# A change to a kernel

A Trainium2 kernel in raw Bass. Each change is traced through the code before it is run; then its result is given, and at the end why.

## The inputs

From the reference program:

~~~python
kernel_name = 'mk_decoder_postln_d2_seqx_r4_f53d2a'
~~~

The reference program's inputs, by name, type and shape:

~~~text
x: float32 [16, 128, 512]
ctx_2048: float32 [16, 128, 512]
pos_BxS2: int32 [16, 128]
itok_BxS_4096_4607: int32 [16, 128]
mask_BxS2_bk0: bool [16, 128]
L0_attn_A_log: float32 [512, 16]
L0_attn_x_proj_w: float32 [32, 512]
L0_attn_x_proj_b: float32 [32]
L0_attn_dt_proj_w: float32 [512, 512]
L0_attn_dt_proj_b: float32 [512]
L0_attn_out_proj_w: float32 [512, 512]
L0_attn_out_proj_b: float32 [512]
L0_xattn_Wq: float32 [2048, 512]
L0_xattn_Wk: float32 [512, 512]
L0_xattn_Wv: float32 [512, 512]
L0_xattn_Wo: float32 [512, 2048]
L0_xattn_q_norm_w: float32 [128]
L0_xattn_k_norm_w: float32 [128]
L0_ffn_W_g: float32 [2048, 512]
L0_ffn_W_u: float32 [2048, 512]
L0_ffn_W_d: float32 [512, 2048]
L1_attn_Wq: float32 [512, 512]
L1_attn_Wk: float32 [128, 512]
L1_attn_Wv: float32 [128, 512]
L1_attn_Wo: float32 [512, 512]
L1_xattn_norm_w: float32 [512]
L1_xattn_wq: float32 [512, 512]
L1_xattn_wk: float32 [512, 512]
L1_xattn_wv: float32 [512, 512]
L1_xattn_wo: float32 [512, 512]
L1_xattn_wg: float32 [512, 512]
L1_ffn_gate_w: float32 [64, 512]
L1_ffn_mask_up_w: float32 [8, 512, 8]
L1_ffn_gate_proj_w: float32 [8, 352, 512]
L1_ffn_up_proj_w: float32 [8, 352, 512]
L1_ffn_down_proj_w: float32 [8, 512, 352]
L1_ffn_inv_map: int32 [8, 8]
~~~

## The kernel

This version passes the check below. Parts that the changes do not touch are left out, as marked.

~~~python
import concourse.bass as bass
from concourse import mybir
from contextlib import ExitStack
F32 = mybir.dt.float32
BF16 = mybir.dt.bfloat16
I32 = mybir.dt.int32
U8 = mybir.dt.uint8
ALU = mybir.AluOpType
ACT = mybir.ActivationFunctionType
AX = mybir.AxisListType
P = 128
SEQS = 16
D = 512
KB = D // P
ROUND = 12582912.0
class Frame:
    def __init__(self, nc, stack):
        self.nc, self.stack = nc, stack
        free = sorted(nc.free_semaphores)
        lasting, even = 4, 54
# ... lines 21 to 27 stand in the diff
        self.identb = self.sb("identb", [P, P], BF16)
        self.neghalf = self.sb("neghalf", [P, 32], F32)
    def sb(self, name, shape, dt, stack=None):
        return (stack or self.stack).enter_context(self.nc.sbuf_tensor(name, shape, dt))
    def ps(self, name, shape, dt, stack):
        return stack.enter_context(self.nc.psum_tensor(name, shape, dt))
    def sem(self, name):
        return self.sem_stack.enter_context(self.nc.semaphore(name, next(self.numbers)))
    def clear_bank(self, b):
        self.sem_stack.close()
        self.numbers = iter(self.banks[b])
        with self.nc.Block() as block:
            @block.gpsimd
            def _(pool):
                pool.sem_clear(range(self.banks[b][0], self.banks[b][-1] + 1))
class Count:
    def __init__(self, frame, name, per=1):
        self.sem, self.per = frame.sem(name), per
    def at(self, s, n=None):
        return s * self.per + (self.per if n is None else n)
class WeightLoader:
    def __init__(self, fr, st, tag, width=2048, buffers=2, stage=None):
        self.fr = fr
        self.WIDTH, self.N = width, buffers
        self.stage = stage or [fr.sb(f"{tag}_wstage{j}", [P, self.WIDTH], F32, st)[:, :] for j in range(buffers)]
        self.loaded = [fr.sem(f"{tag}_wloaded{j}") for j in range(buffers)]
        self.high_done = fr.sem(f"{tag}_whigh")
        self.chunks = []
    def add(self, dram, high, low, func=ACT.Copy):
# ... lines 57 to 60 left out
    def sync(self, sp, low_done, first=0, last=None):
        for c, (src, _, low, _) in list(enumerate(self.chunks))[first:last]:
            if c >= self.N:
                sp.wait_ge(self.high_done, c - self.N + 1)
                sp.wait_ge(low_done, c - self.N + 1)
            sp.dma_start(self.stage[c % self.N][:, 0:src.shape[1]], src).then_inc(self.loaded[c % self.N], 16)
    def scalar(self, act, first=0, last=None):
        for c, (src, high, _, func) in list(enumerate(self.chunks))[first:last]:
# ... lines 69 to 73 left out
        for c, (src, high, low, _) in list(enumerate(self.chunks))[first:last]:
# ... lines 75 to 80 left out
def setup(fr, c_ident):
    nc = fr.nc
    loaded, made = fr.sem("setup_loaded"), fr.sem("setup_made")
    with nc.Block() as block:
        @block.sync
        def _(sp):
# ... lines 87 to 89 left out
        def _(dve):
# ... lines 91 to 93 left out
class LayerNorm:
    STEPS = 5
    def __init__(self, fr, st, tag, eps=1e-5, r=None):
        self.fr, self.eps = fr, eps
        self.r = fr.sb(f"{tag}_ln_r", [P, D], F32, st) if r is None else r
        self.stats = fr.sb(f"{tag}_ln_stats", [P, 6], F32, st)
        self.mv = fr.sb(f"{tag}_ln_mv", [P, 2], F32, st)
        self.ve = fr.sb(f"{tag}_ln_ve", [P, 1], F32, st)
        self.rstd = fr.sb(f"{tag}_ln_rstd", [P, 1], F32, st)
        self.steps = Count(fr, f"{tag}_ln_steps", self.STEPS)
        self.power = Count(fr, f"{tag}_ln_power")
        self.passed = fr.sem(f"{tag}_ln_passed")
    def vector(self, dve, s, branch, branch_free, factor=None):
        X, c = self.fr.X[:, s, :], self.steps
# ... lines 108 to 132 left out
class QuarterNorm:
    QS = SEQS // 4
    def __init__(self, fr, st, tag, eps=1e-5):
        self.fr, self.eps = fr, eps
        self.stats = fr.sb(f"{tag}_qn_stats", [P, self.QS, 6], F32, st)
        self.mv = fr.sb(f"{tag}_qn_mv", [P, self.QS, 2], F32, st)
        self.ve = fr.sb(f"{tag}_qn_ve", [P, self.QS], F32, st)
        self.rstd = fr.sb(f"{tag}_qn_rstd", [P, self.QS], F32, st)
        self.stat = Count(fr, f"{tag}_qn_stat", self.QS)
        self.aggr = Count(fr, f"{tag}_qn_aggr", 2)
        self.power = Count(fr, f"{tag}_qn_power")
        self.normed = Count(fr, f"{tag}_qn_normed", self.QS)
        self.passed = fr.sem(f"{tag}_qn_passed")
# ... lines 146 to 167 left out
class Quantizer:
    def __init__(self, fr, st, tag, least=None):
        self.fr, self.least = fr, least
        self.amax = fr.sb(f"{tag}_q_amax", [P, 1], F32, st)
        self.s = fr.sb(f"{tag}_q_s", [P, 1], F32, st)
        self.r = fr.sb(f"{tag}_q_r", [P, 1], F32, st)
        self.t = fr.sb(f"{tag}_q_t", [P, D], F32, st)
        self.q = fr.sb(f"{tag}_q_int", [P, D], BF16, st)
        self.steps = Count(fr, f"{tag}_q_steps", 6)
    def vector(self, dve, s, y, inverse):
# ... lines 178 to 187 left out
        dve.tensor_scalar(self.t[:, :], self.t[:, :], -128.0, ROUND, ALU.max, ALU.add).then_inc(c.sem, 1)
    def scalar(self, act, s):
        act.wait_ge(self.steps.sem, self.steps.at(s, 5))
        act.activation(self.q[:, :], self.t[:, :], ACT.Copy, bias=-ROUND).then_inc(self.steps.sem, 1)
def stage_ffn(fr, w_g, w_u, w_d, *next_weights):
# ... lines 193 to 196 left out
    TW = QS * P
    CW, BUFS = 1024, 5
    with ExitStack() as st:
# ... lines 200 to 211 left out
        invw = [fr.sb(f"f_invw{j}", [P, P], F32, st) for j in range(2)]
        invb = [fr.sb(f"f_invb{j}", [P, TW], F32, st) for j in range(2)]
# ... lines 214 to 219 left out
        ps_g = [fr.ps(f"f_psg{j}", [P, TW], F32, st) for j in range(2)]
# ... lines 221 to 227 stand in the diff
        power = Count(fr, "f_pow")
        y_ready = Count(fr, "f_y")
        inv_wide = Count(fr, "f_invwide")
        inv_turned = Count(fr, "f_invturned")
        inv_ready = Count(fr, "f_invready")
# ... lines 233 to 239 left out
        high = Count(fr, "f_high", HB)
# ... lines 241 to 246 stand in the diff
                chunks.append((src[:, a:a + CW], dst[:, :, :, :].rearrange("p b k n -> p (b k n)")[:, a:a + CW]))
# ... lines 248 to 250 left out
        def ahead(q, b, at):
# ... lines 252 to 257 left out
        def _(sp):
            for c, (src, _) in enumerate(chunks):
                if c >= BUFS:
                    sp.wait_ge(signed, c - BUFS + 1)
                sp.dma_start(wstage[c % BUFS], src).then_inc(w_loaded[c % BUFS], 16)
            sp.wait_ge(signed, len(chunks))
            at = 0
            for src in next_weights:
                sp.dma_start(fr.ahead[:, at:at + src.shape[1]], src).then_inc(fr.ahead_loaded, 16)
                at += src.shape[1]
        @block.gpsimd
        def _(pool):
# ... lines 270 to 292 left out
        def _(dve):
# ... lines 294 to 312 left out
            def widen(s):
                j = s % 2
                dve.wait_ge(qz[j].steps.sem, qz[j].steps.at(s // 2, 3))
                if s >= 2:
                    dve.wait_ge(inv_turned.sem, inv_turned.at(s - 2))
                dve.tensor_copy(invw[j][:, :], inv[:, s:s + 1].broadcast_to([P, P])).then_inc(inv_wide.sem, 1)
            def gate_scale(q, b):
                dve.wait_ge(g_done.sem, g_done.at(q, b + 1))
                if b == 0:
                    dve.wait_ge(inv_ready.sem, inv_ready.at(QS * q + QS - 1))
# ... lines 323 to 325 left out
                dve.tensor_tensor(gs[b % 2][:, :], ps_g[b % 2][:, :], invb[q % 2][:, :], ALU.mult).then_inc(scaled.sem, 1)
# ... lines 327 to 332 left out
                dve.tensor_tensor(prod[b % 2][:, :], ps_u[b % 2][:, :], silu[b % 2][:, :], ALU.mult).then_inc(prod_done.sem, 1)
# ... lines 334 to 339 stand in the diff
                normal(s)
# ... lines 341 to 344 left out
            for q in range(TQ):
                for b in range(HB):
# ... lines 347 to 351 left out
                    for at, step in ((-1, statistics), (0, normal), (1, quantize), (1, widen)):
                        s = ahead(q, b, at)
# ... lines 354 to 359 left out
                    if q and b in (4, 8, 12):
# ... lines 361 to 366 stand in the diff
                ln.vector_end(dve, s)
        @block.scalar
        def _(act):
# ... lines 370 to 382 left out
            def copy_inverse(s):
                act.wait_ge(inv_turned.sem, inv_turned.at(s))
# ... lines 385 to 391 stand in the diff
                if n >= 2:
                    act.wait_ge(prod_done.sem, n - 1)
                act.activation(silu[b % 2][:, :], gs[b % 2][:, :], ACT.Silu).then_inc(silu_done.sem, 1)
            def high_part(q, b):
                act.wait_ge(prod_done.sem, prod_done.at(q, b + 1))
# ... lines 397 to 402 stand in the diff
                copy_inverse(s)
                for c in ((0, 1), (2,), (3, 4), (5, 6))[s]:
                    sign(c)
            for q in range(TQ):
                for b in range(HB):
# ... lines 408 to 415 left out
                    for at, step in ((2, integers), (5, copy_q), (5, copy_inverse)):
# ... lines 417 to 422 stand in the diff
            def turn_q(s):
# ... lines 424 to 429 left out
                mm.then_inc(q_turned.sem, 1)
# ... lines 431 to 437 stand in the diff
# ... lines 438 to 463 left out
            def up_rows(b, s):
# ... lines 465 to 467 left out
                for w, out in ((sg, ps_g), (su, ps_u)):
                    for k in range(KB):
# ... lines 470 to 475 stand in the diff
                for b in range(2):
                    up_rows(b, s)
            for q in range(TQ):
                for b in range(HB):
# ... lines 480 to 483 left out
# ... lines 484 to 489 stand in the diff
def stage_moe(fr, w_router, w_sections, inv_map, expert_id, part_mask, out, scale_dram):
    nc = fr.nc
    G, E = 8, 64
    GE = E // G
    IB = 3
    I = IB * P
    R = 2 * 4 * GE
    M = 2 * R
    S = len(SECTIONS)
# ... lines 499 to 501 left out
    TW = T // TQ
# ... lines 503 to 505 left out
    RING = 4
    with ExitStack() as st:
# ... lines 508 to 526 left out
        top = fr.sb("m_top", [P, SEQS, 8], F32, st)
# ... lines 528 to 530 left out
        scale = [fr.sb(f"m_scale{j}", [P, TW], F32, st) for j in range(RING)]
# ... lines 532 to 540 left out
        bank = [fr.ps(f"m_bank{j}", [P, 512], F32, st) for j in range(8)]
# ... lines 542 to 621 left out
        def _(sp):
# ... lines 623 to 626 left out
            def next_weights(c):
# ... lines 628 to 1092 left out
def stage_xattn(fr, positions, freqs, norms, ctxT, wq, wk, wv, wo):
    nc = fr.nc
    HD, KV, GH = 128, 4, 4
# ... lines 1096 to 1139 left out
        top = fr.sb("a_top", [P, GH], F32, st)
        shift = fr.sb("a_shift", [P, GH], F32, st)
# ... lines 1142 to 1147 left out
        ps_t = [fr.ps(f"a_pst{j}", [P, 512], F32, st) for j in range(2)]
        ps_v = fr.ps("a_psv", [P, 512], F32, st)
        ps_o = fr.ps("a_pso", [P, 512], F32, st)
        wl = WeightLoader(fr, st, "a", 1024, 3, wstage)
        wlow = fr.sem("a_wlow")
        for src, h, l in ((wk, wkh[:, :, :].rearrange("p k n -> p (k n)"), wkl[:, :, :].rearrange("p k n -> p (k n)")),
                          (wq, wqh[:, :, :, :].rearrange("p g k n -> p (g k n)"), wql[:, :, :, :].rearrange("p g k n -> p (g k n)")),
                          (wv, wvh[:, :, :].rearrange("p k n -> p (k n)"), wvl[:, :, :].rearrange("p k n -> p (k n)"))):
# ... lines 1156 to 1186 left out
        topped = Count(fr, "a_topped", 4)
        shifted = Count(fr, "a_shifted", 4)
# ... lines 1189 to 1200 left out
        def turns(turn, eng):
            turn(0, 0, start=0)
            turn(1, 1, start=1)
            with eng.Fori(1, SEQS // 2 - 1) as i:
                turn(2 * i, 0)
                turn(2 * i + 1, 1)
            turn(SEQS - 2, 0, last_x=True)
            turn(SEQS - 1, 1, last=True, last_x=True)
# ... lines 1209 to 1227 left out
            def turn(s, p, start=None, last=False, last_x=False):
                for g in range(4):
                    if g == 0 and not last_x:
                        context(s + 2)
                    if start == 0 and g:
                        wl.sync(sp, wlow, first_wo + 2 * g + 1, min(first_wo + 2 * g + 3, nchunks))
                    if g and not last:
                        turn_chunk(s + 1, 2 * g - 2, 1 - p)
                        turn_chunk(s + 1, 2 * g - 1, 1 - p)
# ... lines 1237 to 1319 left out
            def turn(s, p, start=None, last=False, last_x=False):
                for g in range(4):
                    if g and not last:
                        turned_low(s + 1, 2 * g - 2)
                    if not last_x:
                        if g == 0:
                            x_copy(s + 2)
                            angles(s + 2)
                        if g == 2:
                            c_low_part(s + 2, p)
                        if g == 3:
                            tables(s + 2, p)
                    if g == 0 and start is None:
                        ln.gpsimd(pool, s - 2)
                    if g and not last:
                        turned_low(s + 1, 2 * g - 1)
                    if not last:
                        front(s + 1, g, 1 - p)
                    if start == 0:
                        wl.vector(pool, wlow, *wo_part(g))
# ... lines 1340 to 1517 left out
            def turn(s, p, start=None, last=False, last_x=False):
                for g in range(4):
                    maxima(s, g, p)
                    if g:
                        prob_low(s, g - 1)
                    elif start != 0:
                        prob_low(s - 1, 3)
                    if g == 0 and start is None:
                        end(s - 2)
                    normalize(s, g)
                    if g == 0 and not last_x:
                        x_low_part(s + 2, p)
                    if not last:
                        chunk(s + 1, 2 * g, 1 - p)
                    if g:
                        attn_low(s, g - 1)
                    elif start != 0:
                        attn_low(s - 1, 3)
                    if g == 2 and not last_x:
                        bound(s + 2)
                    if not last:
                        chunk(s + 1, 2 * g + 1, 1 - p)
                    if g == 1 and start is None:
                        ln.vector_end(dve, s - 2)
# ... lines 1542 to 1634 left out
            def turn(s, p, start=None, last=False, last_x=False):
                for g in range(4):
                    scores(s, g, p)
                    if g:
                        turn_probs(s, g - 1)
                    elif start != 0:
                        turn_probs(s - 1, 3)
                    if not last:
                        chunk(s + 1, 2 * g, 1 - p)
                    if g:
                        values(s, g - 1, p)
                    elif start != 0:
                        values(s - 1, 3, 1 - p)
                    if g == 0 and not last_x:
                        turn_x(s + 2, p)
                    if not last:
                        chunk(s + 1, 2 * g + 1, 1 - p)
                    if start == 1 and g == 0:
                        pe.wait_ge(wlow, nchunks)
                    if start != 0:
                        if g == 0 and last_x:
                            pe.wait_ge(out_read.sem, out_read.at(s - 2))
                        project(s - 1, g)
# ... lines 1658 to 1668 left out
def late(s, k):
    return not isinstance(s, int) or s >= k
# ... lines 1671 to 1677 left out
    turn(0, 0, first=True)
# ... lines 1679 to 1684 left out
def stage_ssm(fr, x_in, xT, w_dt, b_dt, w_x, b_x, w_out, b_out, a_log, bc_dram):
# ... lines 1686 to 1688 left out
    TW = QS * P
    UNITS = N * QS
    RING, LAG = 8, 5
    with ExitStack() as st:
        wl = WeightLoader(fr, st, "s", 1024, 3)
        wlow = fr.sem("s_wlow")
# ... lines 1695 to 1697 left out
        for src, (h, l) in ((w_dt, wdt), (w_x, wx), (w_out, wout)):
# ... lines 1699 to 1778 left out
        def bank(kind, q, i=0):
# ... lines 1780 to 2073 left out
        def _(pe):
# ... lines 2075 to 2188 left out
class SplitNorm:
    QS = SEQS // 4
    def __init__(self, fr, st, tag, eps=1e-5):
        self.fr, self.eps = fr, eps
        self.stats = fr.sb(f"{tag}_qn_stats", [P, self.QS, 6], F32, st)
        self.mv = fr.sb(f"{tag}_qn_mv", [P, self.QS, 2], F32, st)
        self.ve = fr.sb(f"{tag}_qn_ve", [P, self.QS], F32, st)
        self.rstd = fr.sb(f"{tag}_qn_rstd", [P, self.QS], F32, st)
        self.stat = Count(fr, f"{tag}_qn_stat", self.QS)
        self.aggr = Count(fr, f"{tag}_qn_aggr")
        self.power = Count(fr, f"{tag}_qn_power", 2)
        self.normed = Count(fr, f"{tag}_qn_normed", self.QS)
# ... lines 2201 to 2220 left out
        X = self.fr.X[:, self.QS * q + s, :]
# ... lines 2222 to 2231 left out
def groups_before(s, g):
    if isinstance(s, int):
        return 0 if s < 0 else 4 * SEQS if s >= SEQS else 4 * s + g
# ... lines 2235 to 2243 stand in the diff
        self.kd = [sb(f"{tag}_kd{j}", [P, 2, 4, key_groups, P], BF16, st) for j in range(2)]
        self.v = [sb(f"{tag}_v{j}", [P, key_groups * P], F32, st) for j in range(2)]
# ... lines 2246 to 2252 stand in the diff
        self.pT = sb(f"{tag}_pT", [P, 4 * P], F32, st)
# ... lines 2254 to 2256 left out
        self.ps_s = ps(f"{tag}_pss", [P, 512], F32, st)
        self.ps_v = ps(f"{tag}_psv", [P, 512], F32, st)
        self.diag = Count(fr, f"{tag}_diag")
        self.q_ready = Count(fr, f"{tag}_qready")
# ... lines 2261 to 2267 stand in the diff
        self.high = Count(fr, f"{tag}_high", 4)
# ... lines 2269 to 2272 left out
    def clear(self, pool, j, g):
        b = self.kd[j][:, :, :, :, :].rearrange("p x h c t -> p (x h c t)")
        n = b.shape[1] // 4
        pool.memset(b[:, g * n:(g + 1) * n], 0.0).then_inc(self.diag.sem, 1)
    def scores(self, pe, s, g, p, bias):
# ... lines 2278 to 2289 left out
        else:
            pe.wait_ge(self.other.exps.sem, self.other.exps.at(len(self.other.single) - 1))
# ... lines 2292 to 2294 left out
        mm = three(pe, out[:, :].rearrange("p (h t) -> p h t", h=4), (self.qTh[p][:, g, :], self.qTl[p][:, g, :]),
                   (self.kd[p][:, 0, :, k, :], self.kd[p][:, 1, :, k, :]), False, True)
        mm.then_inc(self.scored.sem, 1)
    def alone(self, s):
        return isinstance(s, int) and s in self.single
    def prob_of(self, s, g):
        return self.second if self.alone(s) and g % 2 else self.prob
    def scores_of(self, s, g):
        return self.other.ps_s if self.alone(s) and g % 2 else self.ps_s
# ... lines 2304 to 2327 left out
    def exponentials(self, act, s, g, p):
        act.wait_ge(self.shifted.sem, self.shifted.at(s, g + 1))
# ... lines 2330 to 2336 left out
        if g == 0 and late(s, 2):
# ... lines 2338 to 2344 stand in the diff
        act.wait_ge(self.turned.sem, self.turned.at(s, g + 1))
        if g or late(s, 1):
            act.wait_ge(self.pv.sem, self.pv.at(s, g) if g else self.pv.at(s - 1))
        if self.alone(s):
            act.activation(self.pT[:, :], self.ps_t[:, :], ACT.Copy).then_inc(self.low.sem, 1)
            act.sem_inc(self.high.sem, 1)
        else:
# ... lines 2352 to 2365 stand in the diff
        dve.wait_ge(self.high.sem, self.high.at(s, g + 1))
        dve.tensor_tensor(self.pTl.rearrange("p h t -> p (h t)"), self.ps_t[:, :],
                          self.pTh.rearrange("p h t -> p (h t)"), ALU.subtract).then_inc(self.low.sem, 1)
    def divide(self, dve, s, p):
# ... lines 2370 to 2372 left out
        dve.reciprocal(self.rtotal[:, :], self.total[p][:, :]).then_inc(self.recip.sem, 1)
        dve.wait_ge(self.recip.sem, self.recip.at(s))
        dve.tensor_tensor(self.o[:, :].rearrange("p (h d) -> p h d", h=16),
                          self.ps_v[:, :].rearrange("p (h d) -> p h d", h=16),
                          self.rtotal[:, :].unsqueeze(2).broadcast_to([P, 16, self.HW]), ALU.mult).then_inc(self.o_ready.sem, 1)
def stage_pair(fr, rope, causal, ctxT, x_q, x_k, x_v, x_o, x_g, norm, mask_row, mask_col):
    nc = fr.nc
    NQ, NK = 512, 128
    LAG = 4
    EPS = 1e-6
    with ExitStack() as st:
# ... lines 2384 to 2401 stand in the diff
        invo = fr.sb("b_invo", [P, 1], F32, st)
# ... lines 2403 to 2408 left out
        km = fr.sb("b_km", [P, NK], F32, st)
# ... lines 2410 to 2416 stand in the diff
        wl = WeightLoader(fr, st, "c", 1024, 5, [W[:, 1024 * j:1024 * (j + 1)] for j in range(5)])
        wlow = fr.sem("c_wlow")
        for n, src in (("k", x_k), ("v", x_v), ("q", x_q), ("g", x_g), ("o", x_o)):
            h, l = (fr.sb(f"c_w{n}{x}", [P, KB, D], BF16, st) for x in "hl")
            weights[n] = (h, l)
            wl.add(src, h[:, :, :].rearrange("p k n -> p (k n)"), l[:, :, :].rearrange("p k n -> p (k n)"))
        nchunks = len(wl.chunks)
# ... lines 2424 to 2442 left out
        gated = fr.sb("c_gated", [P, D], F32, st)
# ... lines 2444 to 2457 stand in the diff
        proj = Count(fr, "b_proj", 2)
# ... lines 2459 to 2493 left out
# ... lines 2494 to 2501 stand in the diff
            with eng.Fori(3, 6) as i:
                turn(2 * i, 0)
                turn(2 * i + 1, 1)
            for t in range(12, SEQS + LAG + 2):
                turn(t, t % 2)
        def weight_chunk(t, g):
            c = 4 * t + g if isinstance(t, int) else -1
            return c if 0 <= c < nchunks else None
        @block.sync
        def _(sp):
            sp.dma_start(qm[:, :], causal).then_inc(loaded, 16)
# ... lines 2513 to 2524 stand in the diff
# ... lines 2525 to 2546 left out
        def _(pool):
            pool.memset(krd[:, :], 0.0).then_inc(core.diag.sem, 1)
# ... lines 2549 to 2551 left out
            pool.wait_ge(core.diag.sem, 1)
# ... lines 2553 to 2575 left out
            def turn(t, p):
                s, m = t, t - LAG
                for g in range(4):
                    if g == 0 and live(s + 1):
                        rotate(s + 1)
                    if g == 2:
                        if live(s - 2):
                            ln.gpsimd(pool, s - 2)
                        if live(m + 2):
                            context_low(m + 2, p)
                    if g == 3:
                        if live(m - 2):
                            mln.gpsimd(pool, m - 2)
                        if live(m + 2):
                            norm_power(m + 2)
                            mask_row_of(m + 2, p)
                    c = weight_chunk(t, g)
                    if c is not None:
                        wl.vector(pool, wlow, c, c + 1)
                    if isinstance(t, int) and t in (0, 1):
                        mcore.clear(pool, t, g)
            turns(turn, pool, -2)
        @block.scalar
        def _(act):
# ... lines 2600 to 2645 left out
            def queries_high(n, j):
                act.wait_ge(mproj.sem, mproj.at(n, 2))
                act.activation(mcore.qTh[j][:, :, :].rearrange("p g t -> p (g t)"), bank[2][:, :], ACT.Copy,
                               scale=PairCore.HW ** -0.5).then_inc(mq_high.sem, 1)
# ... lines 2650 to 2654 left out
            def turn(t, p):
                s, m = t, t - LAG
                o = 1 - p
                for g in range(4):
# ... lines 2659 to 2710 left out
# ... lines 2711 to 2732 stand in the diff
# ... lines 2733 to 2737 left out
            def rotate(k, src, m, r, heads, col, part, j, done, turned):
# ... lines 2739 to 2748 left out
            def scales(k, j):
                dve.wait_ge(qx.steps.sem, qx.steps.at(k, 2))
                if late(k, 2):
                    dve.wait_ge(core.v_ready.sem, core.v_ready.at(k - 2))
                dve.tensor_scalar(sc[j][:, :], sw[:, 0:3], inv[:, j:j + 1], None, ALU.mult).then_inc(scaled.sem, 1)
# ... lines 2754 to 2758 left out
            def values(k, j):
# ... lines 2760 to 2762 left out
                dve.scalar_tensor_tensor(core.vl[j], bank[2][:, NK:2 * NK], sc[j][:, 2:3], core.vh[j],
                                         ALU.mult, ALU.subtract).then_inc(core.v_ready.sem, 1)
# ... lines 2765 to 2831 left out
            def turn(t, p):
                s, m = t, t - LAG
                o = 1 - p
                for g in range(4):
# ... lines 2836 to 2897 left out
                    if g == 2 and live(m + 1):
# ... lines 2899 to 2935 stand in the diff
            turns(turn, dve, 0)
        @block.tensor
        def _(pe):
            def edge(count, n, part=None):
                if isinstance(n, int):
                    wait_of(pe, count, n, part)
            def turn_x(n):
                pe.wait_ge(qx.steps.sem, qx.steps.at(n))
                wait_of(pe, core.k_ready, n - 1)
                out = bank[2][:, 0:256].bitcast(BF16)
                for k in range(KB):
# ... lines 2947 to 2954 stand in the diff
                for k in range(KB):
# ... lines 2956 to 2963 stand in the diff
# ... lines 2964 to 2967 left out
            def turn_query(n):
                pe.wait_ge(q_rot.sem, q_rot.at(n))
                wait_of(pe, o_low, n - LAG - 2)
# ... lines 2971 to 2974 left out
            def turn_key(n):
                pe.wait_ge(k_rot.sem, k_rot.at(n))
                pe.wait_ge(core.v_ready.sem, core.v_ready.at(n))
                wait_of(pe, mcore.q_ready, n - LAG)
# ... lines 2979 to 2981 left out
            def turn_output(s):
                pe.wait_ge(qo.steps.sem, qo.steps.at(s))
                wait_of(pe, core.q_ready, s + 2)
                edge(n_low, s + 2 - LAG)
                edge(o_low, s - LAG)
                out = bank[1][:, 0:256].bitcast(BF16)
                for k in range(KB):
# ... lines 2989 to 2996 stand in the diff
# ... lines 2997 to 3007 left out
            def weights_split(n, chunks):
                if isinstance(n, int) and n == 0:
                    pe.wait_ge(wlow, chunks)
# ... lines 3011 to 3022 left out
            def keys(n, j):
                pe.wait_ge(c_low.sem, c_low.at(n))
                wait_of(pe, ln.steps, n + LAG - 3, 1)
# ... lines 3026 to 3028 left out
            def turn_norm(n):
                pe.wait_ge(xn_ready.sem, xn_ready.at(n))
                wait_of(pe, q_mul, n + LAG)
# ... lines 3032 to 3064 left out
            def turn(t, p):
                s, m = t, t - LAG
                o = 1 - p
                for g in range(4):
# ... lines 3069 to 3110 left out
                    if live(m):
                        mcore.turn_probs(pe, m, g, core, groups_before(s, g + 1))
# ... lines 3113 to 3115 left out
                        mcore.values(pe, m - 1, 3, o)
# ... lines 3117 to 3128 stand in the diff
    def __init__(self, fr, st, tag, first, eps=1e-5):
        self.fr, self.first, self.eps = fr, first, eps
        self.stats = [fr.sb(f"{tag}_ln_stats{j}", [P, 6], F32, st) for j in range(2)]
        self.mv = [fr.sb(f"{tag}_ln_mv{j}", [P, 2], F32, st) for j in range(2)]
        self.ve = [fr.sb(f"{tag}_ln_ve{j}", [P, 1], F32, st) for j in range(2)]
        self.rstd = [fr.sb(f"{tag}_ln_rstd{j}", [P, 1], F32, st) for j in range(2)]
        self.steps = Count(fr, f"{tag}_ln_steps")
        self.stat = Count(fr, f"{tag}_ln_stat", 3)
        self.power = Count(fr, f"{tag}_ln_power")
# ... lines 3138 to 3153 left out
        X = self.fr.X[:, self.first + t, :]
        dve.tensor_scalar(X, X, self.mv[j][:, 0:1], self.rstd[j][:, 0:1], ALU.subtract, ALU.mult).then_inc(self.steps.sem, 1)
class PairQuantizer(Quantizer):
    def vector(self, dve, s, y, inverse):
        c = self.steps
        dve.tensor_reduce(self.amax[:, :], y, AX.X, ALU.max, apply_absolute_value=True).then_inc(c.sem, 1)
# ... lines 3160 to 3162 left out
        dve.reciprocal(self.s[:, :], inverse).then_inc(c.sem, 1)
# ... lines 3164 to 3264 left out
def decoder_program(nc, arrays, out):
# ... lines 3266 to 3269 left out
    with ExitStack() as stack:
        fr = Frame(nc, stack)
        setup(fr, arrays["c_ident"])
        with ExitStack() as lent:
            for n, name in enumerate(ORDER):
                stage, operands = STAGES[name]
# ... lines 3276 to 3281 stand in the diff
def kernel(**inputs):
# ... lines 3283 to 3289 stand in the diff
        host[f"in_{name}_dram"] = a
        arrays[name] = nc.dram_tensor(f"in_{name}_dram", a.shape, mybir.dt.from_np(a.dtype), kind="ExternalInput").ap()
# ... lines 3292 to 3295 left out
~~~

## The check

Each version is built for the chip and then run in the instruction-level simulator with its race detector on. The run must end, and the outputs must be finite and agree with the reference within bounds. A version can fail by a data race, a semaphore race, a deadlock, NaN or inf, wrong values, a read of memory that it has not written, or a refusal by the build. The simulator fills memory that was never written with NaN and refuses most reads of bytes that still belong to an earlier tile.

## Change 1, to the kernel above

~~~diff
--- before.py
+++ after.py
@@ -21,7 +21,7 @@
         self.banks = [free[lasting:lasting + even], free[lasting + even:]]
         self.numbers = iter(free[:lasting - 1])
         self.ahead_loaded = stack.enter_context(nc.semaphore("ahead_loaded", free[lasting - 1]))
-        self.ahead = None
+        self.ahead, self.ahead_int, self.ahead_scale = None, None, None
         self.sem_stack = stack.enter_context(ExitStack())
         self.X = self.sb("X", [P, SEQS, D], F32)
         self.ident = self.sb("ident", [P, P], F32)
@@ -221,7 +221,14 @@
         ps_u = [fr.ps(f"f_psu{j}", [P, TW], F32, st) for j in range(2)]
         ps_o = [fr.ps(f"f_pso{j}", [P, D], F32, st) for j in range(2)]
         ps_q = fr.ps("f_psq", [P, D], BF16, st)
-        ps_i = fr.ps("f_psi", [P, P], F32, st)
+        ps_i = fr.ps("f_psi", [P, 2 * P], F32, st)
+        ones = fr.sb("f_ones", [P, P], F32, st)
+        wsum = fr.sb("f_wsum", [P, 2, 4], F32, st)
+        rsw = fr.sb("f_rsw", [P, 4], F32, st)
+        sizes = [src.shape[1] for src in next_weights]
+        starts = [sum(sizes[:n]) for n in range(4)]
+        pieces = [(0, 0, 0, 1024), (0, 1, 1024, 2048), (1, 0, starts[1], starts[2]), (2, 0, starts[2], starts[3]),
+                  (3, 0, starts[3], starts[3] + 1024), (3, 1, starts[3] + 1024, starts[3] + 2048)]
         w_loaded = [fr.sem(f"f_wloaded{j}") for j in range(BUFS)]
         signed = fr.sem("f_signed")
         stat_steps = Count(fr, "f_stat", 3)
@@ -241,6 +248,12 @@
         low = Count(fr, "f_low", HB)
         down = Count(fr, "f_down")
         out_read = Count(fr, "f_outread")
+        w_summed = fr.sem("f_wsummed")
+        w_total = fr.sem("f_wtotal")
+        w_scale = fr.sem("f_wscale")
+        w_clip = fr.sem("f_wclip")
+        w_round = fr.sem("f_wround")
+        w_int = fr.sem("f_wint")
         chunks = []
         for a in range(0, KB * H, CW):
             for src, dst in ((w_g, sg), (w_u, su)):
@@ -334,6 +347,24 @@
             def end(s):
                 dve.wait_ge(down.sem, down.at(s))
                 ln.vector(dve, s, ps_o[s % 2][:, :], out_read.sem, inv[:, s:s + 1])
+            def weight_scales():
+                dve.wait_ge(w_total, 1)
+                for k in range(4):
+                    ins = dve.tensor_scalar(fr.ahead_scale[:, k:k + 1], ps_i[:, P + k:P + k + 1], 1.0 / (sizes[k] * P), 1e-5, ALU.mult, ALU.add)
+                ins.then_inc(w_scale, 1)
+                dve.wait_ge(w_scale, 1)
+                dve.reciprocal(rsw[:, :], fr.ahead_scale[:, :]).then_inc(w_scale, 1)
+                dve.wait_ge(w_scale, 2)
+                dve.tensor_scalar(fr.ahead_scale[:, 0:1], fr.ahead_scale[:, 0:1], PairCore.HW ** -0.5, None, ALU.mult).then_inc(w_scale, 1)
+            def weight_clip(n):
+                k, _, a, z = pieces[n]
+                dve.tensor_scalar(fr.ahead[:, a:z], fr.ahead[:, a:z], rsw[:, k:k + 1], 1.0, ALU.mult, ALU.min).then_inc(w_clip, 1)
+            def weight_round(n):
+                _, _, a, z = pieces[n]
+                dve.wait_ge(w_clip, n + 1)
+                dve.tensor_scalar(fr.ahead[:, a:z], fr.ahead[:, a:z], -1.0, ROUND, ALU.max, ALU.add).then_inc(w_round, 1)
+            dve.memset(ones[:, :], 1.0).then_inc(w_summed, 1)
+            dve.memset(wsum[:, :, :], 0.0).then_inc(w_summed, 1)
             statistics(0)
             statistics(1)
             for s in range(QS):
@@ -361,6 +392,12 @@
                         end(QS * (q - 1) + b // 4 - 1)
                     if q and b in (7, 11, 15):
                         ln.vector_end(dve, QS * (q - 1) + (b - 7) // 4)
+                    if q == 3 and b == 0:
+                        weight_scales()
+                    if q == 3 and b in (1, 2, 5, 6, 9, 10):
+                        weight_clip((1, 2, 5, 6, 9, 10).index(b))
+                    if q == 3 and b in (2, 3, 6, 8, 10, 11):
+                        weight_round((2, 3, 6, 8, 10, 11).index(b))
             product(TQ - 1, HB - 1)
             for s in range(QS * (TQ - 1) - 1, SEQS):
                 end(s)
@@ -385,7 +422,7 @@
                 q, r = s // QS, s % QS
                 if q >= 2:
                     act.wait_ge(scaled.sem, scaled.at(q - 2))
-                act.activation(invb[q % 2][:, r * P:(r + 1) * P], ps_i[:, :], ACT.Copy).then_inc(inv_ready.sem, 1)
+                act.activation(invb[q % 2][:, r * P:(r + 1) * P], ps_i[:, 0:P], ACT.Copy).then_inc(inv_ready.sem, 1)
             def gate(q, b):
                 act.wait_ge(scaled.sem, scaled.at(q, b + 1))
                 n = HB * q + b
@@ -397,6 +434,18 @@
                 if q >= 2 and b == 0:
                     act.wait_ge(down.sem, down.at(QS * (q - 1) - 1))
                 act.activation(pTh[q % 2][:, b, :], prod[b % 2][:, :], ACT.Copy).then_inc(high.sem, 1)
+            def weight_sum(n):
+                k, half, a, z = pieces[n]
+                if n == 0:
+                    act.wait_ge(fr.ahead_loaded, 64)
+                    act.wait_ge(w_summed, 2)
+                act.activation(fr.ahead_int[:, a:z], fr.ahead[:, a:z], ACT.Abs, accum_out=wsum[:, half, k:k + 1]).then_inc(w_summed, 1)
+            def weight_int(n):
+                _, _, a, z = pieces[n]
+                act.wait_ge(w_round, n + 1)
+                if n == 0:
+                    act.wait_ge(w_summed, 2 + len(pieces))
+                act.activation(fr.ahead_int[:, a:z], fr.ahead[:, a:z], ACT.Copy, bias=-ROUND).then_inc(w_int, 1)
             for s in range(QS):
                 integers(s)
                 copy_q(s)
@@ -417,6 +466,10 @@
                         s = ahead(q, b, at)
                         if s is not None:
                             step(s)
+                    if q == 2 and b % 2 == 0 and b // 2 < len(pieces):
+                        weight_sum(b // 2)
+                    if q == 3 and b in (3, 4, 7, 9, 11, 12):
+                        weight_int((3, 4, 7, 9, 11, 12).index(b))
             high_part(TQ - 1, HB - 1)
         @block.tensor
         def _(pe):
@@ -431,7 +484,7 @@
                 pe.wait_ge(inv_wide.sem, inv_wide.at(s))
                 if s:
                     pe.wait_ge(inv_ready.sem, inv_ready.at(s - 1))
-                pe.transpose(ps_i[:, :], invw[j][:, :], fr.ident[:, :]).then_inc(inv_turned.sem, 1)
+                pe.transpose(ps_i[:, 0:P], invw[j][:, :], fr.ident[:, :]).then_inc(inv_turned.sem, 1)
             def up(q, b):
                 n = HB * q + b
                 if b == 0:
@@ -470,6 +523,12 @@
                         mm = pe.matmul(out[b][:, cols], w[:, b, k, :], qT[0][:, k, cols], start=k == 0, stop=k == KB - 1)
                     if s == QS - 1:
                         mm.then_inc((g_done if w is sg else u_done).sem, 1)
+            def weight_totals():
+                pe.wait_ge(w_summed, 2 + len(pieces))
+                pe.wait_ge(inv_ready.sem, inv_ready.at(SEQS - 1))
+                for half in range(2):
+                    mm = pe.matmul(ps_i[:, P:P + 4], ones[:, :], wsum[:, half, :], start=half == 0, stop=half == 1)
+                mm.then_inc(w_total, 1)
             for s in range(QS):
                 turn_q(s)
                 pe.wait_ge(qT_ready.sem, qT_ready.at(s))
@@ -484,6 +543,8 @@
                     s = ahead(q, b, 4)
                     if s is not None:
                         turn_q(s)
+                    if q == 3 and b == 0:
+                        weight_totals()
             for s in range(QS * (TQ - 1), SEQS):
                 for part in range(4):
                     project(s, part)
@@ -2235,9 +2296,9 @@
     return s * 4 + g
 class PairCore:
     GH, HW = 4, 32
-    def __init__(self, fr, st, tag, key_groups, scale, ps_t, key_count, single):
+    def __init__(self, fr, st, tag, key_groups, ps_t, key_count, single):
         self.single, self.second, self.other = single, None, None
-        self.fr, self.KG, self.SCALE, self.ps_t = fr, key_groups, scale, ps_t
+        self.fr, self.KG, self.ps_t = fr, key_groups, ps_t
         sb, ps = fr.sb, fr.ps
         self.qTh = [sb(f"{tag}_qTh{j}", [P, 4, P], BF16, st) for j in range(2)]
         self.qTl = [sb(f"{tag}_qTl{j}", [P, 4, P], BF16, st) for j in range(2)]
@@ -2246,7 +2307,6 @@
         self.vh = [v[:, :].bitcast(BF16)[:, 0:key_groups * P] for v in self.v]
         self.vl = [v[:, :].bitcast(BF16)[:, key_groups * P:2 * key_groups * P] for v in self.v]
         self.prob = sb(f"{tag}_prob", [P, 4, P], F32, st)
-        self.top = sb(f"{tag}_top", [P, 4], F32, st)
         self.shift = [sb(f"{tag}_shift{j}", [P, 4], F32, st) for j in range(2)]
         self.total = [sb(f"{tag}_total{j}", [P, 16], F32, st) for j in range(2)]
         self.rtotal = sb(f"{tag}_rtotal", [P, 16], F32, st)
@@ -2261,7 +2321,6 @@
         self.k_ready = Count(fr, f"{tag}_kready", key_count)
         self.v_ready = Count(fr, f"{tag}_vready")
         self.scored = Count(fr, f"{tag}_scored", 4)
-        self.topped = Count(fr, f"{tag}_topped", 4)
         self.shifted = Count(fr, f"{tag}_shifted", 4)
         self.exps = Count(fr, f"{tag}_exps", 4)
         self.turned = Count(fr, f"{tag}_turned", 4)
@@ -2338,7 +2397,7 @@
             act.wait_ge(self.recip.sem, self.recip.at(s - 2))
         for h in range(4):
             e = act.activation(self.prob_of(s, g)[:, h, :], self.scores_of(s, g)[:, h * P:(h + 1) * P], ACT.Exp,
-                               bias=self.shift[g % 2][:, h:h + 1], scale=self.SCALE,
+                               bias=self.shift[g % 2][:, h:h + 1],
                                accum_out=self.total[p][:, 4 * g + h:4 * g + h + 1])
         e.then_inc(self.exps.sem, 1)
     def high_part(self, act, s, g):
@@ -2352,14 +2411,10 @@
             act.activation(self.pTh.rearrange("p h t -> p (h t)"), self.ps_t[:, :], ACT.Copy).then_inc(self.high.sem, 1)
     def maxima(self, dve, s, g):
         dve.wait_ge(self.scored.sem, self.scored.at(s, g + 1))
-        if g or late(s, 1):
-            dve.wait_ge(self.shifted.sem, self.shifted.at(s, g) if g else self.shifted.at(s - 1))
-        dve.tensor_reduce(self.top[:, :], self.scores_of(s, g)[:, :].rearrange("p (h t) -> p h t", h=4), AX.X,
-                          ALU.max).then_inc(self.topped.sem, 1)
-        dve.wait_ge(self.topped.sem, self.topped.at(s, g + 1))
         if g >= 2 or late(s, 1):
             dve.wait_ge(self.exps.sem, self.exps.at(s, g - 1) if g >= 2 else self.exps.at(s - 1, g + 3))
-        dve.tensor_scalar(self.shift[g % 2][:, :], self.top[:, :], -self.SCALE, None, ALU.mult).then_inc(self.shifted.sem, 1)
+        dve.tensor_reduce(self.shift[g % 2][:, :], self.scores_of(s, g)[:, :].rearrange("p (h t) -> p h t", h=4), AX.X,
+                          ALU.max, negate=True).then_inc(self.shifted.sem, 1)
     def low_part(self, dve, s, g):
         if self.alone(s):
             return
@@ -2384,18 +2439,13 @@
         ps_t = fr.ps("b_pst", [P, 512], F32, st)
         bank = [fr.ps(f"b_bank{j}", [P, 512], F32, st) for j in range(3)]
         ln = LayerNorm(fr, st, "b")
-        core = PairCore(fr, st, "b", 1, PairCore.HW ** -0.5, ps_t, 1, range(0, LAG))
+        core = PairCore(fr, st, "b", 1, ps_t, 1, range(0, LAG))
         qx, qo = PairQuantizer(fr, st, "b", 1e-5), PairQuantizer(fr, st, "bo", 1e-5)
         sizes = [KB * NQ, KB * NK, KB * NK, KB * D]
         starts = [sum(sizes[:n]) for n in range(4)]
         W = fr.ahead
-        assert W.shape[1] == sum(sizes)
-        Wi = fr.sb("b_wi", [P, sum(sizes)], BF16, st)
+        Wi, sw = fr.ahead_int, fr.ahead_scale
         wq, wk, wv, wo = (Wi[:, a:a + n].rearrange("p (k n) -> p k n", k=KB) for a, n in zip(starts, sizes))
-        ones = fr.sb("b_ones", [P, P], F32, st)
-        wsum = fr.sb("b_wsum", [P, 4], F32, st)
-        sw = fr.sb("b_sw", [P, 4], F32, st)
-        rsw = fr.sb("b_rsw", [P, 4], F32, st)
         table = fr.sb("b_table", [P, 2, NQ], F32, st)
         mask = fr.sb("b_mask", [P, 512], BF16, st)
         inv = fr.sb("b_inv", [P, 2], F32, st)
@@ -2410,7 +2460,7 @@
         kr = fr.sb("b_kr", [P, NK], F32, st)
         krd = fr.sb("b_krd", [P, 4 * (P + 32)], F32, st)
         mln = LayerNorm(fr, st, "c")
-        mcore = PairCore(fr, st, "c", 4, 1.0, ps_t, 64, range(SEQS - LAG, SEQS))
+        mcore = PairCore(fr, st, "c", 4, ps_t, 64, range(SEQS - LAG, SEQS))
         core.second, mcore.second = mcore.prob, core.prob
         core.other, mcore.other = mcore, core
         weights = {}
@@ -2444,14 +2494,6 @@
         oTh = fr.sb("c_oTh", [P, KB * P], BF16, st)
         oTl = fr.sb("c_oTl", [P, KB * P], BF16, st)
         loaded = fr.sem("b_loaded")
-        wsummed = fr.sem("b_wsummed")
-        wtotal = fr.sem("b_wtotal")
-        wo_summed = fr.sem("b_wosummed")
-        wo_total = fr.sem("b_wototal")
-        wscale = fr.sem("b_wscale")
-        wclip = fr.sem("b_wclip")
-        wround = fr.sem("b_wround")
-        wdone = fr.sem("b_wdone")
         mask_done = fr.sem("b_maskdone")
         x_turned = Count(fr, "b_xturned")
         xT_ready = Count(fr, "b_xTready")
@@ -2494,8 +2536,6 @@
         mout_done = Count(fr, "c_out")
         out_gated = Count(fr, "c_outgated")
         block = st.enter_context(nc.Block())
-        pieces = [(0, 0, sizes[0] // 2), (0, sizes[0] // 2, sizes[0]), (1, starts[1], starts[2]), (2, starts[2], starts[3]),
-                  (3, starts[3], starts[3] + sizes[3])]
         def turns(turn, eng, first):
             for t in range(first, 6):
                 turn(t, t % 2)
@@ -2513,12 +2553,7 @@
             sp.dma_start(table[:, :, :].rearrange("p a n -> p (a n)"), rope).then_inc(loaded, 16)
             for dst, src in ((xn[0:1, :].bitcast(I32), mask_row), (mcol_i[:, :], mask_col), (normw[:, :], norm)):
                 sp.dma_start(dst, src).then_inc(loaded, 16)
-            sp.wait_ge(wdone, 2)
-            wl.sync(sp, wlow, 0, 2)
-            sp.wait_ge(wdone, 4)
-            wl.sync(sp, wlow, 2, 3)
-            sp.wait_ge(wdone, 5)
-            wl.sync(sp, wlow, 3)
+            wl.sync(sp, wlow)
             def context(s):
                 if late(s, 1):
                     sp.wait_ge(c_high.sem, c_high.at(s - 1))
@@ -2711,22 +2746,7 @@
                     c = weight_chunk(t, g)
                     if c is not None:
                         wl.scalar(act, c, c + 1)
-            def weight_int(n):
-                _, a, b = pieces[n]
-                act.wait_ge(wround, n + 1)
-                act.activation(Wi[:, a:b], W[:, a:b], ACT.Copy, bias=-ROUND).then_inc(wdone, 1)
-            act.wait_ge(fr.ahead_loaded, 64)
-            for k in (1, 2):
-                a, b = starts[k], starts[k + 1]
-                act.activation(Wi[:, a:b], W[:, a:b], ACT.Abs, accum_out=wsum[:, k:k + 1]).then_inc(wsummed, 1)
-            turn(-2, 0)
-            _, a, b = pieces[4]
-            act.activation(Wi[:, a:b], W[:, a:b], ACT.Abs, accum_out=wsum[:, 3:4]).then_inc(wo_summed, 1)
-            for n in range(4):
-                weight_int(n)
-            turn(-1, 1)
-            weight_int(4)
-            turns(turn, act, 0)
+            turns(turn, act, -2)
         @block.vector
         def _(dve):
             def quantize_x(k, j):
@@ -2899,37 +2919,14 @@
                         memory_values(m + 1, o)
                     if g == 3 and live(m + 2):
                         norm_apply(m + 2)
-            def weight_round(n):
-                k, a, b = pieces[n]
-                dve.tensor_scalar(W[:, a:b], W[:, a:b], rsw[:, k:k + 1], 1.0, ALU.mult, ALU.min).then_inc(wclip, 1)
-                dve.wait_ge(wclip, n + 1)
-                dve.tensor_scalar(W[:, a:b], W[:, a:b], -1.0, ROUND, ALU.max, ALU.add).then_inc(wround, 1)
             quantize_x(0, 0)
-            dve.memset(ones[:, :], 1.0).then_inc(wsummed, 1)
             turn(-2, 0)
-            dve.wait_ge(fr.ahead_loaded, 64)
-            dve.tensor_reduce(wsum[:, 0:1], W[:, 0:sizes[0]], AX.X, ALU.add, apply_absolute_value=True).then_inc(wsummed, 1)
-            dve.wait_ge(wtotal, 1)
-            for k in range(3):
-                ins = dve.tensor_scalar(sw[:, k:k + 1], bank[1][:, k:k + 1], 1.0 / (sizes[k] * P), 1e-5, ALU.mult, ALU.add)
-            ins.then_inc(wscale, 1)
-            dve.wait_ge(wscale, 1)
-            dve.reciprocal(rsw[:, 0:3], sw[:, 0:3]).then_inc(wscale, 1)
             scales(0, 0)
-            dve.wait_ge(wscale, 2)
-            for n in range(4):
-                weight_round(n)
             dve.wait_ge(loaded, 80)
             dve.tensor_copy(mask[:, :], qm[:, :]).then_inc(mask_done, 1)
             dve.wait_ge(mask_done, 1)
             quantize_x(1, 1)
             turn(-1, 1)
-            dve.wait_ge(wo_total, 1)
-            dve.tensor_scalar(sw[:, 3:4], mcore.ps_v[:, 0:1], 1.0 / (sizes[3] * P), 1e-5, ALU.mult, ALU.add).then_inc(wscale, 1)
-            dve.wait_ge(wscale, 3)
-            dve.reciprocal(rsw[:, 3:4], sw[:, 3:4]).then_inc(wscale, 1)
-            dve.wait_ge(wscale, 4)
-            weight_round(4)
             dve.tensor_copy(mcol[:, :], mcol_i[:, :].bitcast(U8)).then_inc(masks, 1)
             dve.tensor_scalar(mrow[:, :, :].rearrange("p s t -> p (s t)"), xn[0:1, :].bitcast(U8), 1e30, -1e30,
                               ALU.mult, ALU.add).then_inc(masks, 4)
@@ -2947,8 +2944,6 @@
                     mm = pe.transpose(out[:, k * P:(k + 1) * P], qx.q[:, k * P:(k + 1) * P], fr.identb[:, :])
                 mm.then_inc(x_turned.sem, 1)
             def project_queries(n, j):
-                if isinstance(n, int) and n == 0:
-                    pe.wait_ge(wdone, 2)
                 pe.wait_ge(xT_ready.sem, xT_ready.at(n))
                 if late(n, 3):
                     pe.wait_ge(oT_ready.sem, oT_ready.at(n - 3))
@@ -2956,8 +2951,6 @@
                     mm = pe.matmul(bank[1][:, :], xT[j][:, k, :], wq[:, k, :], start=(k == 0), stop=(k == KB - 1))
                 mm.then_inc(proj.sem, 1)
             def project_keys(n, j):
-                if isinstance(n, int) and n == 0:
-                    pe.wait_ge(wdone, 4)
                 wait_of(pe, g_tanh, n - LAG - 1)
                 if late(n, 1):
                     pe.wait_ge(core.k_ready.sem, core.k_ready.at(n - 1))
@@ -2989,8 +2982,6 @@
                     mm = pe.transpose(out[:, k * P:(k + 1) * P], qo.q[:, k * P:(k + 1) * P], fr.identb[:, :])
                 mm.then_inc(o_turned.sem, 1)
             def branch(s):
-                if isinstance(s, int) and s == 0:
-                    pe.wait_ge(wdone, 5)
                 pe.wait_ge(oT_ready.sem, oT_ready.at(s))
                 wait_of(pe, out_gated, s - LAG)
                 edge(mcore.v_ready, s + 2 - LAG)
@@ -3117,12 +3108,8 @@
                     if g == 0 and live(m + 1):
                         turn_norm(m + 1)
             turn(-2, 0)
-            pe.wait_ge(wsummed, 4)
-            pe.matmul(bank[1][:, 0:3], ones[:, :], wsum[:, 0:3], start=True, stop=True).then_inc(wtotal, 1)
             turn(-1, 1)
             pe.wait_ge(mcore.diag.sem, 4)
-            pe.wait_ge(wo_summed, 1)
-            pe.matmul(mcore.ps_v[:, 0:1], ones[:, :], wsum[:, 3:4], start=True, stop=True).then_inc(wo_total, 1)
             turns(turn, pe, 0)
 class TailNorm:
     STEPS = 4
@@ -3276,6 +3263,8 @@
                 fr.clear_bank(n % 2)
                 if name == "ffn":
                     fr.ahead = fr.sb("ahead", [P, 5 * 1024], F32, lent)
+                    fr.ahead_int = fr.sb("ahead_int", [P, 5 * 1024], BF16, lent)
+                    fr.ahead_scale = fr.sb("ahead_scale", [P, 4], F32, lent)
                 stage(fr, *[arrays[n] for n in operands], *scratch.get(name, []))
                 if name == "pair":
                     lent.close()
@@ -3283,7 +3272,7 @@
     import numpy as np
     import concourse.bacc as bacc
     from concourse.bass_utils import run_bass_kernel_spmd
-    nc = bacc.Bacc("TRN2", target_bir_lowering=False, num_devices=1)
+    nc = bacc.Bacc("TRN2", target_bir_lowering=False, num_devices=1, dynamic_dma_scratch_size=1024)
     host, arrays = {}, {}
     for name, array in layout(inputs).items():
         a = np.ascontiguousarray(array)
~~~

### Trace

1. Hunks in order.
- Frame: new names `ahead_int`, `ahead_scale`.
- ffn buffers: `ps_i` widened to [P, 256] F32; `ones`, `wsum` [P,2,4], `rsw`, `pieces`.
- ffn semaphores: six new (`w_summed`, `w_total`, `w_scale`, `w_clip`, `w_round`, `w_int`).
- ffn DVE: `weight_scales`, `weight_clip`, `weight_round`, two memsets; calls at q == 3.
- ffn ACT: `copy_inverse` reads `ps_i[:, 0:P]`; `weight_sum` at q == 2, `weight_int` at q == 3.
- ffn PE: transpose into `ps_i[:, 0:P]`; `weight_totals` into `ps_i[:, P:P + 4]` at q == 3, b == 0.
- PairCore: `SCALE`, `top`, `topped` removed; `maxima` reduces with `negate=True` into `shift`.
- stage_pair: weights and scales come from the frame; eight semaphores, their waits and the weight code are removed.
- decoder_program: two new `lent` tensors; kernel: `dynamic_dma_scratch_size=1024`.

2. Pieces. The old assert gives sizes 2048, 512, 512, 2048, so starts = 0, 2048, 2560, 3072. The pieces are 0:1024, 1024:2048, 2048:2560, 2560:3072, 3072:4096, 4096:5120: disjoint, covering all 5120 columns. `wsum[:, 1, 1]` and `wsum[:, 1, 2]` get no Abs sum, and the memset to 0.0 writes them.

3. Space. `ps_i` is 1024 B, half a bank. With QS = 4 and TW = 512, `ps_g`, `ps_u`, `ps_o` take six banks; `ps_q` (1024 B) and `ps_i` (1024 B) need at most two more, 8 in all. SBUF in ffn grows by 10240 + 16 + 512 + 32 + 16 = 10816 B per partition, and the scratch goes from 16 KiB to 1 KiB, freeing 15360 B. In pair, `Wi` is traded for `ahead_int` at the same size. Semaphores: ffn gains 6, pair loses 10; the existing ffn count is in lines left out.

4. `w_summed`. Two memsets give 2; ACT waits `ahead_loaded` ≥ 64 (four DMAs of 16) and `w_summed` ≥ 2 before its first sum. q == 2, b = 0, 2, ..., 10 gives n = 0..5, final value 8. No ACT increment can occur before the wait for 2, so that wait means both memsets. PE waits for 8, which means all six sums. No ambiguous value exists here.

5. The bank of `ps_i`. Can `weight_totals` collide with `copy_inverse`? `pe.wait_ge(inv_ready.sem, inv_ready.at(SEQS - 1))` waits for 16, after the last ACT read of the bank. `ahead` is left out; no sequence lies beyond quarter 3, so its look-ahead copies belong to q ≤ 2. `start=True` clears the bank's written bits, but only single transposes lived there. DVE then reads columns 128..131 after `dve.wait_ge(w_total, 1)`, with no other user left. The fp32 operands and four-column output are of the same kind as the removed matmul, legal for PE from SBUF into PSUM.

6. Cycle check at q == 3, b == 0. DVE blocks on `w_total` after its b == 0 work. PE reaches `weight_totals` after its own b == 0 body, which needs DVE work of q == 2 or of earlier b == 0 steps, and ACT sums issued in q == 2. Those printed lines form no cycle; the body lines of PE are left out. For `weight_int`: n = 0..5 at b = 3, 4, 7, 9, 11, 12, against rounds at DVE b = 2, 3, 6, 8, 10, 11. Each round comes one b earlier, so ACT never waits on a later DVE step.

7. `weight_scales`. Four tensor_scalars write `ahead_scale`, the last gives `w_scale` = 1, and DVE waits 1. The reciprocal writes `rsw` and gives 2. `dve.wait_ge(w_scale, 2)` stands before the in-place multiply of column 0, so the reciprocal's read of that column is complete, and `rsw` is complete for every later DVE instruction. `rsw[:, 0]` therefore holds the unscaled reciprocal, as the quantisation needs.

8. `weight_clip` has no wait of its own. Is its read of `rsw` ordered? Yes, by the wait for 2 in step 7. Is its overwrite of `fr.ahead` ordered after the DMA and the ACT Abs reads? The chain is `ahead_loaded` 64, then ACT sums, `w_summed` 8, PE matmul, `w_total` 1, DVE wait. All links are completion increments. Clips run at b = 1, 2, 5, 6, 9, 10 and rounds at 2, 3, 6, 8, 10, 11. At b = 2 clip 1 is issued and then round 0 waits `w_clip` ≥ 1; at b = 10 clip 5 precedes round 4, which waits 5. All increments come from one FIFO engine, and each clip n is issued before round n. Pieces are disjoint, so clip 1 and round 0 share no byte.

9. `weight_int` writes `ahead_int[a:z]`, earlier written by the Abs on the same engine. `act.wait_ge(w_summed, 2 + len(pieces))` at n == 0 closes that overwrite, and `w_round` ≥ n + 1 orders the read. `w_int` and the third `w_scale` increment are never waited on inside ffn. Between them and the readers in pair lie the end of the ffn block and the block of `clear_bank`, the boundary every stage result in `X` crosses; how the builder closes a block the Trainium skill does not say. The removed `wdone`, `wscale` and `ahead_loaded` waits waited only for work that now sits before that boundary, also those ahead of the reuse of `W` as stage by `wl.sync(sp, wlow)`.

10. The softmax scale. `HW ** -0.5` now sits in `sw[:, 0]`, which `scales` multiplies into `sc[j][:, 0]`, the factor for the queries; rotation is linear. The mask bias in `scores` is no longer multiplied by 0.177, which leaves a large negative mask effective. For `mcore` the scale was 1.0, with `queries_high` scaling already. `exp(score − max)` with the negated maximum as bias is the same function. The lines that use `sc[j][:, 0]` are left out.

11. `maxima`. The removed `shifted` wait protected `top`, now gone. The reduce writes `shift[g % 2]`, last read by the exponentials two groups back. s = 0, g = 0 and 1: no wait, no earlier reader. g = 2: `exps.at(0, 1)` = 1, group 0 done. s = 1, g = 0: `exps.at(0, 3)` = 3, group 2 done. s = 1, g = 1: `exps.at(0, 4)` = 4, group 3 done. The previous DVE write of the same slot is ordered through `shifted` and `exps`. The PSUM read stays after `scored`, and ACT's read of the same bank follows `shifted`, now raised by the reduce itself. The `exps` wait moves ahead of the reduce, but previously blocked DVE one instruction later, so no new cycle arises. Lines 2304 to 2327 are left out, so any remaining use of `topped` there cannot be checked.

12. ACT in pair: `turns(turn, act, -2)` runs t = −2..5, the same turns as before. The removed PE matmuls on `bank[1]` and `mcore.ps_v` leave later users that begin their own groups; `mcore.diag` ≥ 4 is kept. DVE's `scales(0, 0)` still waits on `qx.steps`.

13. Weighing. No printed line yields a certain fault. The riskiest new access is `weight_totals` writing the bank of `ps_i`, closed by the wait on `inv_ready.at(SEQS - 1)`; next is the unguarded `weight_clip`, closed by the waits on `w_total` and `w_scale`. Residual risk lies in space, the smaller scratch, `negate=True`, and pair orderings in omitted lines. The version is expected to pass.

Verdict before the run: it passes the check (chance of passing: 66 in 100).

### Result

The version passed the check. It also gave the right result on a Trainium2 chip.

## Why change 1 passed

A near version failed with a data race:

~~~text
PsumBankConflict: PSUM bank conflict (core 0): Activation READ(f_psi) and the earlier DVE READ(f_psi) both use PSUM bank 7, partitions 0-31, and nothing orders them: the earlier instruction is DVE instruction #1955 and engine Activation is only synchronized with DVE instructions through #1951.
[cut]
~~~

From that version to this one:

~~~diff
--- before.py
+++ after.py
@@ -393,5 +393,5 @@
                     if q and b in (7, 11, 15):
                         ln.vector_end(dve, QS * (q - 1) + (b - 7) // 4)
-                    if q == 2 and b == 14:
+                    if q == 3 and b == 0:
                         weight_scales()
                     if q == 3 and b in (1, 2, 5, 6, 9, 10):
@@ -526,4 +526,5 @@
             def weight_totals():
                 pe.wait_ge(w_summed, 2 + len(pieces))
+                pe.wait_ge(inv_ready.sem, inv_ready.at(SEQS - 1))
                 for half in range(2):
                     mm = pe.matmul(ps_i[:, P:P + 4], ones[:, :], wsum[:, half, :], start=half == 0, stop=half == 1)
@@ -543,5 +544,5 @@
                     if s is not None:
                         turn_q(s)
-                    if q == 2 and b == 13:
+                    if q == 3 and b == 0:
                         weight_totals()
             for s in range(QS * (TQ - 1), SEQS):
~~~

The riskiest place is the PSUM bank of `ps_i`. It now holds the transposed inverses in `ps_i[:, 0:P]`, read by ACT in `copy_inverse`, and the weight totals in `ps_i[:, P:P + 4]`, written by PE and read by DVE in `weight_scales`. The columns are disjoint, which does not help. The Trainium skill, "PSUM — Partial Sum Buffer", states that two engines on one bank and quadrant at once raise an error on trn2, read against read and disjoint columns included.

One chain keeps them apart. `pe.wait_ge(inv_ready.sem, inv_ready.at(SEQS - 1))` waits for 16, the last `copy_inverse`. The matmuls then raise `w_total`, and `dve.wait_ge(w_total, 1)` precedes the DVE reads. No ACT read of the bank follows.

The near version lacked that wait, ran `weight_totals` at `q == 2 and b == 13` and `weight_scales` at `q == 2 and b == 14`. A `copy_inverse` was still to come. The message names it: ACT READ(f_psi) against the earlier DVE instruction #1955 in bank 7, with ACT synchronized only through #1951. The only printed DVE read of `ps_i` is in `weight_scales`, and the only printed ACT read is in `copy_inverse`. The wait added without the move to `q == 3` is not run.

The trace in hindsight. Step 5 decided it: it treated `ps_i` as one bank, found the wait for 16 on `inv_ready`, and placed the DVE read behind `w_total`.

The count "pair loses 10" in step 3 stands on recount: eight named semaphores plus `topped` in two cores.

Steps 5 and 6 rested on the left-out `ahead` and PE loop body, step 9 on the block boundary, steps 10 and 11 on left-out uses of `sc` and `topped`. The pass and the right result on the chip settle space, the 1024-byte scratch, `negate=True` and the orderings in pair for these inputs.

To carry over. When a change packs a second result into free columns of a PSUM tensor that another engine still reads, check that a semaphore chain orders the new matmul and its reader against each of that engine's accesses to the bank, as here by putting them after its last one; disjoint columns and read-only access do not keep them apart.
